# First-chunk schedule of the ternary FFN kernel: order of sums, transposes and threshold steps, slot order of the down-weight loads, split of sums over two engines, threshold arithmetic

A Trainium2 kernel in raw Bass, reviewed for correctness before it was run.

## The reference

~~~python
import numpy as np
import jax
import jax.numpy as jnp
def _softmax(x, axis=-1):
    return jax.nn.softmax(x, axis=axis)
def _gelu(x):
    return jax.nn.gelu(x, approximate=True)
def _silu(x):
    return jax.nn.silu(x)
def _sigmoid(x):
    return jax.nn.sigmoid(x)
def _layernorm(x, axis=-1, eps=1e-05):
    m = jnp.mean(x, axis=axis, keepdims=True)
    v = jnp.var(x, axis=axis, keepdims=True)
    return (x - m) / jnp.sqrt(v + eps)
def _scatter_add(tgt, idx, src, axis=0):
    return tgt.at[idx].add(src)
def _segment_sum(src, seg, n):
    return jax.ops.segment_sum(src, seg, n)
kernel_name = 'mk_adaln_ffn_d1_seqx_r4_18b7fc'
def setup_inputs(seed: int=0):
    np.random.seed(seed)
    _w = jnp.asarray
    def _rec_inputs():
        import jax
        import jax.numpy as jnp
        _rk = jax.random.key(seed)
        x = -0.000125 + 0.9999 * jax.random.normal(jax.random.fold_in(_rk, 1), (64, 64, 1024), jnp.float32)
        _lenS = 64 - jax.random.randint(jax.random.fold_in(_rk, 7), (64,), 0, max(1, 64 // 4) + 1, jnp.int32)
        _lenS2 = 64 - jax.random.randint(jax.random.fold_in(_rk, 8), (64,), 0, max(1, 64 // 4) + 1, jnp.int32)
        cond_128 = 0.0061147 + 1.02565 * jax.random.normal(jax.random.fold_in(_rk, 11), (64, 128), jnp.float32)
        return (x, cond_128)
    x, cond_128 = _rec_inputs()
    def _L0_cond_setup():
        import jax, jax.numpy as jnp
        import numpy as np
        K = 8
        T = 1.0
        D_EMBD = 128
        IN_C = 64
        OUT_C = 64
        BS = 32
        H = 1024
        HID = 128
        key = jax.random.key(seed)
        ks = jax.random.split(key, 10)
        s = lambda fan_in: 1.0 / np.sqrt(fan_in)
        return {'x': jax.random.normal(ks[0], (BS, IN_C, H), dtype=jnp.float32), 'embedding': jax.random.normal(ks[1], (BS, D_EMBD), dtype=jnp.float32), 'W0': jax.random.normal(ks[2], (D_EMBD, HID), dtype=jnp.float32) * s(D_EMBD), 'b0': jnp.zeros((HID,), dtype=jnp.float32), 'W1': jax.random.normal(ks[3], (HID, HID), dtype=jnp.float32) * s(HID), 'b1': jnp.zeros((HID,), dtype=jnp.float32), 'W2': jax.random.normal(ks[4], (HID, K), dtype=jnp.float32) * s(HID), 'b2': jnp.zeros((K,), dtype=jnp.float32), 'weight': jax.random.normal(ks[5], (K, OUT_C, IN_C, 1), dtype=jnp.float32) * s(IN_C), 'bias_k': jax.random.normal(ks[6], (K, OUT_C), dtype=jnp.float32) * 0.1}
    _L0_cond_all = _L0_cond_setup()
    _L0_cond_in = {k: v for k, v in _L0_cond_all.items() if k in ('W0', 'b0', 'W1', 'b1', 'W2', 'b2', 'weight', 'bias_k')}
    del _L0_cond_all
    def _L0_ffn_setup():
        import jax, jax.numpy as jnp
        import numpy as np
        EPS = 1e-05
        def _bitlinear(x, w):
            scale = jnp.mean(jnp.abs(w))
            q = jnp.round(jnp.clip(w / (scale + EPS), -1.0, 1.0))
            deq = q * scale
            return x @ deq.T
        key = jax.random.key(seed)
        k1, k2, k3, k4 = jax.random.split(key, 4)
        B, S, H, I = (4, 512, 1024, 2752)
        return {'hidden_states': jax.random.normal(k1, (B, S, H), dtype=jnp.float32), 'w_gate': jax.random.normal(k2, (I, H), dtype=jnp.float32) * 0.02, 'w_up': jax.random.normal(k3, (I, H), dtype=jnp.float32) * 0.02, 'w_down': jax.random.normal(k4, (H, I), dtype=jnp.float32) * 0.02}
    _L0_ffn_all = _L0_ffn_setup()
    _L0_ffn_in = {k: v for k, v in _L0_ffn_all.items() if k in ('w_gate', 'w_up', 'w_down')}
    del _L0_ffn_all
    return {'x': x, 'cond_128': cond_128, 'L0_cond_W0': _L0_cond_in['W0'], 'L0_cond_b0': _L0_cond_in['b0'], 'L0_cond_W1': _L0_cond_in['W1'], 'L0_cond_b1': _L0_cond_in['b1'], 'L0_cond_W2': _L0_cond_in['W2'], 'L0_cond_b2': _L0_cond_in['b2'], 'L0_cond_weight': _L0_cond_in['weight'], 'L0_cond_bias_k': _L0_cond_in['bias_k'], 'L0_ffn_w_gate': _L0_ffn_in['w_gate'], 'L0_ffn_w_up': _L0_ffn_in['w_up'], 'L0_ffn_w_down': _L0_ffn_in['w_down']}
def reference(x, cond_128, L0_cond_W0, L0_cond_b0, L0_cond_W1, L0_cond_b1, L0_cond_W2, L0_cond_b2, L0_cond_weight, L0_cond_bias_k, L0_ffn_w_gate, L0_ffn_w_up, L0_ffn_w_down):
    import jax
    import jax.numpy as jnp
    def _L0_cond_ref(x, embedding, W0, b0, W1, b1, W2, b2, weight, bias_k):
        import jax, jax.numpy as jnp
        import numpy as np
        K = 8
        T = 1.0
        D_EMBD = 128
        IN_C = 64
        OUT_C = 64
        BS = 32
        H = 1024
        HID = 128
        h = jax.nn.gelu(embedding @ W0 + b0, approximate=False)
        h = jax.nn.gelu(h @ W1 + b1, approximate=False)
        att = jax.nn.softmax((h @ W2 + b2) / T, axis=-1)
        agg_w = jnp.einsum('bk,koi->boi', att, weight[..., 0])
        agg_b = att @ bias_k
        out = jnp.einsum('boi,bih->boh', agg_w, x) + agg_b[:, :, None]
        return out
    def _L0_ffn_ref(hidden_states, w_gate, w_up, w_down):
        import jax, jax.numpy as jnp
        import numpy as np
        EPS = 1e-05
        def _bitlinear(x, w):
            scale = jnp.mean(jnp.abs(w))
            q = jnp.round(jnp.clip(w / (scale + EPS), -1.0, 1.0))
            deq = q * scale
            return x @ deq.T
        gate = _bitlinear(hidden_states, w_gate)
        up = _bitlinear(hidden_states, w_up)
        inter = gate * up
        out = _bitlinear(inter, w_down)
        return out
    x = x + _L0_ffn_ref(_L0_cond_ref(x, cond_128, L0_cond_W0, L0_cond_b0, L0_cond_W1, L0_cond_b1, L0_cond_W2, L0_cond_b2, L0_cond_weight, L0_cond_bias_k), L0_ffn_w_gate, L0_ffn_w_up, L0_ffn_w_down)
    return x
_drawn_inputs = setup_inputs
def setup_inputs(seed=0):
    import zlib
    import numpy as np
    out = dict(_drawn_inputs(seed))
    spreads = {'L0_cond_b0': (0.0, 0.8), 'L0_cond_b1': (0.0, 2.0), 'L0_cond_b2': (0.0, 2.0)}
    factors = {'cond_128': 7.162,
     'L0_cond_W0': 6.831,
     'L0_cond_W1': 6.348,
     'L0_cond_W2': 6.016,
     'L0_cond_weight': 2.848,
     'L0_cond_bias_k': 8.0,
     'L0_ffn_w_gate': 2.936,
     'L0_ffn_w_up': 2.809,
     'L0_ffn_w_down': 2.813}
    for name, (base, spread) in spreads.items():
        noise = np.random.default_rng([zlib.crc32(name.encode()), seed]).standard_normal(out[name].shape)
        drawn = base * np.exp(spread * noise) if base else spread * noise
        out[name] = jnp.asarray(drawn.astype(out[name].dtype))
    for name, factor in factors.items():
        out[name] = (out[name] * factor).astype(out[name].dtype)
    return out
~~~

## The kernel before

This version passed the check below.

Parts that the change does not touch are left out, as marked.

~~~python
import concourse.bass as bass
from concourse import mybir
from contextlib import ExitStack
def adaln_ternary_ffn(nc: bass.Bass, x, cond, w0, b0, w1, b1, w2, b2, wk, bias_k, w_gate, w_up, w_down, out):
    f32, bf16, f16, f8, i32 = (mybir.dt.float32, mybir.dt.bfloat16, mybir.dt.float16,
                               mybir.dt.float8e4, mybir.dt.int32)
    ALU, ACT, AX = mybir.AluOpType, mybir.ActivationFunctionType, mybir.AxisListType
    P = 128
    B, C, H = x.shape
    F = w_gate.shape[0]
    NK = wk.shape[0]
    EPS = 1e-5
    TOK = 512
    NT = TOK // P
    NC = B * C // TOK
    BC = TOK // C
    KH = H // P
    FT = F // P
    FR = F - FT * P
    assert FR == 64 and C == 64
    GU = 2 * FT + 1
    UP = FT + 1
    HB = H // TOK
    DN = NT * HB
    OO = P // NK
    OG = C // OO
    CT = 1024
    DP = -(-F // CT)
    L1_LOG = 14
    PROD = 2.0 ** -15
    EXPONENT = 0x7F800000
    NG, ND = FT + 1, KH * DP
    NQ = 2 * NG + ND
    tiles = []
    for w, order in ((w_gate, range(NG)), (w_up, [FT, *range(FT)])):
        for f in order:
            rows = min(P, F - f * P)
            tiles.append((w[f * P:f * P + rows, :], rows, H))
    for r in range(KH):
        for m in range(DP):
            cols = min(CT, F - m * CT)
            tiles.append((w_down[r * P:(r + 1) * P, m * CT:m * CT + cols], P, cols))
    SLOTS = ([("xr", t) for t in range(4)] + [("raw", 0)], [("wd", i) for i in range(5)],
             [("wu", i) for i in range(5)], [("inter", i) for i in range(3, 10)], [("ys", i) for i in range(4)])
    base, wd, wu, it, yy = SLOTS
    loads = []
    loads += [(n, True, True, s) for n, s in enumerate(wd + base + it + wu)]
    loads += [(NG + m, True, False, s) for m, s in zip((19, 20, 21), wd)]
    held = wd[3:] + base + wd[:3] + yy + [("prod", 0)] + it[3:]
    loads += [(NG + m, True, True, s) for m, s in zip([*range(4, 19), *range(4)], held)]
    loads += [(NG + m, False, True, s) for m, s in zip((19, 20, 21), held)]
    HOLD = 9
    loads += [(2 * NG + n, True, False, (base[1:] + wd[:3])[i % 7]) for i, n in enumerate(range(HOLD, ND))]
    last = base[1:] + yy + base[:1]
    loads += [(2 * NG + n, True, True, s) for n, s in enumerate(last)]
    loads += [(2 * NG + n, False, True, last[(n - HOLD) % HOLD]) for n in range(HOLD, ND)]
    def hidden(n):
        return n if n < NG else (n - 1) % NG
    summed = [e for e, (n, s, _, _) in enumerate(loads) if s]
    q_load = {n: e for e, (n, _, q, _) in enumerate(loads) if q}
    assert len(summed) == NQ and sorted(q_load) == list(range(NQ))
    FIRST = 2
    LATE = (NG - 3, NG - 1)
    on_act = [i >= FIRST and i not in LATE if i < NG else i % 4 != 1 if i < 2 * NG else i % 3 != 1 for i in range(NQ)]
    SCD = 3
    def sum_count(i):
        return on_act[i], sum(on_act[k] == on_act[i] for k in range(i + 1))
    order0 = [("T", 0)]
    nt, ns = 1, NG
    def extend(what, first, count):
        order0.extend((what, first + i) for i in range(count))
        return first + count
    for f in range(FT):
        order0.append(("G", f))
        ns = extend("S", ns, 1 if f == 0 else 2 if f < 9 else 3 if f == 9 else 2 if f == 10 else 0 if f < 15 else 2)
        nt = extend("T", nt, 2 if f < 10 or f % 3 else 1)
        if f == 10:
            nt -= 1
            order0.pop()
            order0.append(("M", 1))
    for u in range(UP):
        order0.append(("U", u))
        ns = extend("S", ns, 3 if u < 4 else 0)
        if u == 3:
            order0.append(("M", 2))
        nt = extend("T", nt, min(2 if u < 4 else 1 + u % 2, (2 * NG if u < 4 else NQ) - nt))
    assert nt == NQ and ns == NQ
    ctx = ExitStack()
    with ctx:
        def sb(name, shape, dt):
            return ctx.enter_context(nc.sbuf_tensor(name, shape, dt))
        def sem(name):
            return ctx.enter_context(nc.semaphore(name))
        wgT = sb("wgT", [P, KH, FT * P], f8)
        wuT = sb("wuT", [P, KH, FT * P], f8)
        wrT = sb("wrT", [P, KH, 2 * FR], f8)
        wdT = sb("wdT", [P, FT + 1, H], f8)
        inter = sb("inter", [P, FT, TOK], f32)
        inter_r = sb("inter_r", [P, TOK], f16)
        yp = sb("yp", [P, KH, 2, TOK], f16)
        ys = sb("ys", [P, KH, TOK], f32)
        xa = sb("xa", [P, NT, H], f32)
        xr = sb("xr", [P, NT, H], f32)
        aT = sb("aT", [P, B // 2, C], f32)
        ablk = sb("ablk", [P, NT, P], f32)
        bprod = sb("bprod", [NK, TOK], f32)
        bbc = sb("bbc", [P, TOK], f32)
# ... lines 108 to 110 left out
        ab = sb("ab", [P, 2, TOK], bf16)
        l1 = sb("l1", [P, TOK], bf16)
        p2 = sb("p2", [P, TOK], f32)
        p2b = l1[0:1, :]
        scl = bbc
        raw5 = sb("raw5", [P, CT], f32)
        NM = 4
        msk = sb("msk", [P, NM, CT], f8)
        gts = [ab[:, :, :].rearrange("p a n -> p (a n)"), bbc[:, :].bitcast(bf16)]
        junk = msk[:, :, :].rearrange("p m n -> p (m n)").bitcast(bf16)
        identb = sb("identb", [P, P], bf16)
        onesb = sb("onesb", [P, P], bf16)
        ones = sb("ones", [P, P], f32)
        attT = sb("attT", [NK, B], f32)
        biask = sb("biask", [NK, C], f32)
        wsum = sb("wsum", [P, ND], f32)
        tot = sb("tot", [P, 3], f32)
        mean = sb("mean", [P, 3], f32)
        den = sb("den", [P, 3], f32)
        thr = sb("thr", [P, 3], f32)
        nthr = sb("nthr", [P, 3], f32)
        kk = sb("kk", [P, 3], f32)
        p2t = sb("p2t", [P, NT], f32)
        osc = sb("osc", [P, NT], f32)
        def slot(which, i):
            if which == "xr":
                return xr[:, i, :]
            if which == "raw":
                return raw5[:, :]
            if which == "prod":
                return prod[:, :, :].rearrange("p a n -> p (a n)")
            if which == "inter":
                return inter[:, 2 * i:2 * i + 2, :].rearrange("p a n -> p (a n)")
            if which == "ys":
                return ys[:, 2 * i:2 * i + 2, :].rearrange("p a n -> p (a n)")
            w = {"wu": wuT, "wd": wdT}[which][:, :, :].rearrange("p a n -> p (a n)")
            return w[:, i * 4 * CT:(i + 1) * 4 * CT].bitcast(f32)
        def raw(e):
            n, _, _, s = loads[e]
            return slot(*s)[0:tiles[n][1], 0:tiles[n][2]]
        def part(f, i):
# ... lines 152 to 175 left out
        ps = [ctx.enter_context(nc.psum_tensor(f"ps{i}", [P, TOK], f32)) for i in range(8)]
        GUB, DNB, YB = ps[0:4], ps[4:6], ps[6:8]
        psb = [p[:, :].bitcast(bf16) for p in ps]
        ps8 = [p[:, :].bitcast(f8) for p in ps]
        def quantised(n):
            rows, cols = tiles[n][1:]
            src, buf = raw(q_load[n]), msk[0:rows, n % NM, :]
            both = cols // (2 * P) * 2 * P
            parts = [(src[:, 0:both].rearrange("p (i c) -> p i c", i=2),
                      buf[:, 0:both].rearrange("p (c i) -> p i c", i=2))]
            if cols > both:
                parts.append((src[:, both:cols], buf[:, both:2 * cols - both].rearrange("p (c i) -> p i c", i=2)[:, 0, :]))
            if n % 2 == 0:
                return [(x, y, y) for x, y in parts]
            gt = gts[n // 2 % 2][0:rows, :]
            gt = [gt[:, 0:both].rearrange("p (i c) -> p i c", i=2), gt[:, both:cols]]
            return [(x, y, z) for (x, z), y in zip(parts, gt)]
        s_cond = sem("s_cond")
        s_cond2 = sem("s_cond2")
        s_cond3 = sem("s_cond3")
        s_ident0 = sem("s_ident0")
        s_ident = sem("s_ident")
        s_pe = sem("s_pe")
        s_cv = sem("s_cv")
        s_ca = sem("s_ca")
        s_agg = sem("s_agg")
        s_aggv = sem("s_aggv")
        slots = sorted({s for _, _, _, s in loads})
        s_raw = {s: sem(f"s_raw_{s[0]}{s[1]}") for s in slots}
        s_sum_act = sem("s_sum_act")
        s_sum_dve = sem("s_sum_dve")
        s_tot = sem("s_tot")
        s_totm = sem("s_totm")
        s_mean, s_den, s_thr = sem("s_mean"), sem("s_den"), sem("s_thr")
        s_gt = sem("s_gt")
        s_gtv = sem("s_gtv")
        s_q = sem("s_q")
        s_t = sem("s_t")
        s_te = sem("s_te")
        s_x = sem("s_x")
        s_xr = sem("s_xr")
        s_ablk = sem("s_ablk")
        s_bprod = sem("s_bprod")
        s_bb = sem("s_bb")
        s_bbv = sem("s_bbv")
        s_y = sem("s_y")
        s_yv = sem("s_yv")
        s_abs = sem("s_abs")
        s_l1 = sem("s_l1")
        s_norm = sem("s_norm")
        s_pos = sem("s_pos")
        s_p2 = sem("s_p2")
# ... lines 228 to 252 left out
        def _(sp):
# ... lines 254 to 257 left out
            def load_x(c):
                sp.dma_start(xa[:, :, :], xt[bass.ds(c * NT, NT), :, :].rearrange("t p h -> p t h")).then_inc(s_x, 16)
            def store(c):
                for d in range(DN):
                    t, n = d // HB, d % HB
                    sp.wait_ge(s_o, DN * c + d + 1)
                    sp.dma_start(ot[c * NT + t, :, n * TOK:(n + 1) * TOK],
                                 xr[:, t, n * TOK:(n + 1) * TOK]).then_inc(s_st[t], 16)
            last_in = {}
            for e, (n, _, _, s) in enumerate(loads):
# ... lines 268 to 274 left out
                if s in last_in:
                    n0, _, quant, _ = loads[last_in[s]]
                    if quant:
                        sp.wait_ge(s_q, n0 + 1)
                    else:
                        act, count = sum_count(summed.index(last_in[s]))
                        sp.wait_ge(s_sum_act if act else s_sum_dve, count)
                elif s[0] == "ys":
                    sp.wait_ge(s_yhi, KH)
                    sp.wait_ge(s_ylo, KH)
                last_in[s] = e
                sp.dma_start(raw(e), tiles[n][0]).then_inc(s_raw[s], 16)
            sp.wait_ge(s_xr, NT)
            sp.wait_ge(s_y, KH)
            load_x(1)
            store(0)
            with sp.Fori(1, NC - 1) as c:
                sp.wait_ge(s_xr, NT * c + NT)
                sp.wait_ge(s_y, KH * c + KH)
                load_x(c + 1)
# ... lines 295 to 298 left out
        def raw_arrived(eng, e):
            s = loads[e][3]
            eng.wait_ge(s_raw[s], 16 * sum(x[3] == s for x in loads[:e + 1]))
        @block.gpsimd
        def _(pool):
# ... lines 304 to 313 left out
            def next_chunk(c):
                nc.gpsimd.tensor_tensor(
                    bprod[:, :].rearrange("k (b o) -> k b o", o=C),
                    attT[:, bass.ds(c * BC, BC)].unsqueeze(2).broadcast_to([NK, BC, C]),
                    biask[:, :].unsqueeze(1).broadcast_to([NK, BC, C]), ALU.mult).then_inc(s_bprod, 1)
                for h in range(2):
                    if h == 0:
# ... lines 321 to 326 left out
                    nc.gpsimd.tensor_copy(ablk[h * C:(h + 1) * C, :, h * C:(h + 1) * C],
                                          aT[h * C:(h + 1) * C, bass.ds(c * NT, NT), :]).then_inc(s_ablk, 1)
            pool.wait_ge(s_cv, 8)
            pool.wait_ge(s_cond3, 48)
# ... lines 331 to 333 left out
            for k in range(SCD, KH):
                nc.gpsimd.tensor_tensor(ys[:, k, :], ys[:, k, :], scl[:, :], ALU.mult).then_inc(s_yscp, 1)
            for n in range(1, NQ, 2):
                m = min(n // NG, 2)
                raw_arrived(pool, q_load[n])
                pool.wait_ge(s_thr, m + 1)
                if n >= 4:
                    pool.wait_ge(s_q, n - 3)
                elif n == 3:
                    pool.wait_ge(s_ysc, SCD)
                    pool.wait_ge(s_yscp, KH - SCD)
                rows, cols = tiles[n][1:]
                nc.gpsimd.tensor_scalar(gts[n // 2 % 2][0:rows, 0:cols], raw(q_load[n]),
                                        thr[0:rows, m:m + 1], None, ALU.is_gt).then_inc(s_gt, 1)
            def chunk(c):
                pool.wait_ge(s_y, KH * c + KH)
# ... lines 350 to 355 left out
        def _(pe):
# ... lines 357 to 385 left out
            def conv(c, k):
# ... lines 387 to 393 left out
                for t in range(NT):
                    last = mm(YB[k % 2][:, t * P:(t + 1) * P], xa[:, t, k * P:(k + 1) * P], ablk[:, t, :])
                last.then_inc(s_y, 1)
            def norms(c):
                pe.wait_ge(s_l1, KH * (c + 1))
                mm(YB[0][:, :], onesb[:, :], l1[:, :]).then_inc(s_norm, 1)
            def norms_T(c):
                pe.wait_ge(s_p2b, c + 1)
                for t in range(NT):
                    last = mm(YB[1][:, t:t + 1], p2b[0:1, t * P:(t + 1) * P], onesb[0:1, 0:1])
                last.then_inc(s_p2T, 1)
            def total(m):
                pe.wait_ge(s_tot, m + 1)
                pe.wait_ge(s_sum_act, sum(on_act[:(NG, 2 * NG, NQ)[m]]))
                if m == 0:
                    pe.wait_ge(s_pos, 1)
                else:
                    pe.wait_ge(s_mean, m)
                mm(YB[0][:, 0:1], ones[:, :], tot[:, m:m + 1]).then_inc(s_totm, 1)
            def transpose(n):
                rows, cols = tiles[n][1:]
                pe.wait_ge(s_q, n + 1)
                if n >= 2:
                    pe.wait_ge(s_te, n - 1)
# ... lines 418 to 421 left out
                for q in range(0, width, P):
                    w = min(P, width - q)
                    last = nc.tensor.transpose(bank[0:w, q:q + rows], buf[:, q:q + w], identb[0:rows, 0:rows])
                last.then_inc(s_t, 1)
            def waited(c):
                if not isinstance(c, int):
                    pe.sem_inc(s_turn_pe, 1)
            def group(c, j):
                if j < 4:
                    if not (isinstance(c, int) and c == 0):
                        pe.wait_ge(s_uv, UP * c)
                elif j - 4 < FT:
                    pe.wait_ge(s_gv, FT * c + j - 3)
                else:
                    pe.wait_ge(s_uv, UP * c + j - 3 - FT)
                waited(c)
                for k in range(KH):
# ... lines 439 to 447 left out
                    for i in range(2):
                        last = mm(GUB[j % 4][:, :], w, yp[:, k, i, :], start=(k + i == 0), stop=(k == KH - 1 and i == 1))
                last.then_inc(s_gu, 1)
            def down(c, d):
                t, n = d // HB, d % HB
                if d >= 2:
                    pe.wait_ge(s_o, DN * c + d - 1)
                elif isinstance(c, int) and c == 0:
                    pe.wait_ge(s_te, NQ)
                else:
                    pe.wait_ge(s_o, DN * c)
                cols = slice(n * TOK, (n + 1) * TOK)
                if d == 0:
                    pe.wait_ge(s_ulo, UP * c + 1)
                waited(c)
                mm(DNB[d % 2][:, :], inter_r[:, t * P:(t + 1) * P], wdT[:, FT, cols], start=True, stop=False)
                for f in range(FT):
                    if d == 0:
                        pe.wait_ge(s_ulo, UP * c + f + 2)
                        waited(c)
                    for i in range(2):
                        last = mm(DNB[d % 2][:, :], part(f, i)[:, t * P:(t + 1) * P], wdT[:, f, cols],
                                  start=False, stop=(f == FT - 1 and i == 1))
                last.then_inc(s_dn, 1)
            def downs(c, more):
                for d in range(DN):
                    down(c, d)
                    if more and d == 0:
                        norms(c + 1)
                    if more and d == 1:
                        norms_T(c + 1)
            agg_b(0)
            for k in range(KH):
                conv(0, k)
            norms(0)
            norms_T(0)
            total(0)
            for what, n in order0:
                if what == "T":
                    transpose(n)
                elif what == "M":
                    total(n)
                elif what == "G":
                    if n == 0:
                        pe.wait_ge(s_te, 1)
                    else:
                        pe.wait_ge(s_te, n + 1)
                    group(0, n)
                elif what == "U":
                    pe.wait_ge(s_te, NG + n + 1)
                    group(0, FT + n)
            agg_b(1)
            for k in range(KH):
                conv(1, k)
            downs(0, True)
            def chunk(c, more):
                for j in range(GU):
                    group(c, j)
                    if more and j == UP + 9:
                        agg_b(c + 1)
                    if more and j - UP - 11 in range(KH):
                        conv(c + 1, j - UP - 11)
                downs(c, more)
            with pe.Fori(1, NC - 1) as c:
                chunk(c, True)
            chunk(NC - 1, False)
        @block.scalar
        def _(act):
            def magnitudes(c, k):
                act.wait_ge(s_yv, KH * c + k + 1)
                if k >= 2:
                    act.wait_ge(s_l1, KH * c + k - 1)
                elif not (isinstance(c, int) and c == 0):
                    act.wait_ge(s_l1, KH * c)
                nc.scalar.activation(ab[:, k % 2, :], ys[:, k, :], ACT.Abs).then_inc(s_abs, 1)
            def hi_y(c, k):
                if isinstance(c, int) and c == 0 and k >= SCD:
                    act.wait_ge(s_yscp, k - SCD + 1)
                else:
                    act.wait_ge(s_ysc, KH * c + k + 1 - (0 if isinstance(c, int) and c == 0 else KH - SCD))
                nc.scalar.copy(yp[:, k, 0, :], ys[:, k, :]).then_inc(s_yhi, 1)
            def residual(c, t):
                act.wait_ge(s_x, 16 * (c + 1))
                if isinstance(c, int) and c == 0:
                    act.wait_ge(s_q, NQ)
                else:
                    act.wait_ge(s_st[t], 16 * HB * c)
                nc.scalar.copy(xr[:, t, :], xa[:, t, :]).then_inc(s_xr, 1)
            def raw_sum(i):
                e = summed[i]
                n = loads[e][0]
                rows, col = tiles[n][1], hidden(n) if n < 2 * NG else n - 2 * NG
                if i == NG or i == 2 * NG:
                    act.wait_ge(s_tot, i // NG)
                raw_arrived(act, e)
                a, bufs = sum_count(i)[1], 2 if i < NG else 1
                if a > bufs:
                    act.wait_ge(s_sum_act, a - bufs)
                dst = junk[:, a % 2 * CT:(a % 2 + 1) * CT] if i < NG else g_r[:, :].bitcast(bf16)
                nc.scalar.activation(dst[0:rows, 0:tiles[n][2]], raw(e), ACT.Abs,
                                     accum_out=wsum[0:rows, col:col + 1]).then_inc(s_sum_act, 1)
            act.wait_ge(s_pe, 2)
            nc.scalar.activation(h1, ps[1][:, 0:B], ACT.Gelu, bias=b0_sb).then_inc(s_ca, 1)
            act.wait_ge(s_pe, 3)
            nc.scalar.activation(h2, ps[2][:, 0:B], ACT.Gelu, bias=b1_sb).then_inc(s_ca, 1)
            act.wait_ge(s_cv, 3)
            nc.scalar.activation(ex, lg, ACT.Exp, bias=nmx, accum_out=esum).then_inc(s_ca, 1)
            for n in range(FIRST, FIRST + 2):
                raw_sum(n)
            def copy_T(n):
                act.wait_ge(s_t, n + 1)
                bank = ps8[4 + n % 2]
                pairs = bank[:, 0:KH * P].rearrange("p (q f i) -> p i q f", f=P, i=2)
# ... lines 561 to 575 left out
                if f0 + nf == FT:
                    nc.scalar.copy(wdT[:, FT - 1, r * P:(r + 1) * P], pairs[:, 0, nf // 2, :], saturate=False)
                    for h in range(2):
                        last = nc.scalar.copy(wdT[h * FR:(h + 1) * FR, FT, r * P:(r + 1) * P],
                                              pairs[0:FR, 0, nf // 2 + 1, :], saturate=False)
                last.then_inc(s_te, 1)
            for n in range(FIRST + 2, NG - 3):
                raw_sum(n)
# ... lines 584 to 593 left out
            def gate(c, f):
                act.wait_ge(s_gu, GU * c + f + 1)
                if f == 0 and not (isinstance(c, int) and c == 0):
                    act.wait_ge(s_dn, DN * c)
                if isinstance(c, int) and c == 0:
                    for n, e in q_load.items():
                        if loads[e][3] == ("inter", f // 2):
                            act.wait_ge(s_q, n + 1)
                nc.scalar.copy(inter[:, f, :], GUB[f % 4][:, :]).then_inc(s_gv, 1)
            def up(c, u):
                if u == 0:
                    act.wait_ge(s_gu, GU * c + FT + 1)
                    if isinstance(c, int) and c == 0:
                        before = [n for what, n in order0[:order0.index(("U", 0))] if what == "S"]
                        act.wait_ge(s_sum_act, sum(on_act[:max(before) + 1]))
                    nc.scalar.copy(g_r[C:P, :], GUB[FT % 4][0:C, :]).then_inc(s_gr, 1)
                    act.wait_ge(s_uv, UP * c + 1)
                    nc.scalar.copy(hi_r[C:P, :], prod[C:P, 0, :]).then_inc(s_hir, 1)
                    nc.scalar.copy(inter_r[0:C, :], prod[C:P, 0, :]).then_inc(s_uhi, 1)
                else:
                    act.wait_ge(s_uv, UP * c + u + 1)
                    nc.scalar.copy(part(u - 1, 0), prod[:, u % 2, :]).then_inc(s_uhi, 1)
            for what, n in order0:
                if what == "T" and n:
                    copy_T(n)
                elif what == "G":
                    gate(0, n)
                elif what == "U":
                    up(0, n)
                    if n >= UP - NT - 2 and n < UP - 2:
                        residual(0, n - UP + NT + 2)
                elif what == "S" and on_act[n]:
                    raw_sum(n)
            for k in range(KH):
                magnitudes(1, k)
            for k in range(KH):
                hi_y(1, k)
            def chunk(c, more):
                for f in range(FT):
                    gate(c, f)
                    if f - 4 in range(NT):
                        residual(c, f - 4)
                for u in range(UP):
                    up(c, u)
                    if more and u - 12 in range(KH):
                        magnitudes(c + 1, u - 12)
                if more:
                    for k in range(KH):
                        hi_y(c + 1, k)
            with act.Fori(1, NC - 1) as c:
                chunk(c, True)
            chunk(NC - 1, False)
        @block.vector
        def _(dve):
            V = nc.vector
            def raw_sum(i):
                e = summed[i]
                n = loads[e][0]
                rows, col = tiles[n][1], hidden(n) if n < 2 * NG else n - 2 * NG
                raw_arrived(dve, e)
# ... lines 654 to 659 left out
            dve.wait_ge(s_pe, 4)
            V.tensor_tensor(lg, ps[3][0:B, 0:NK], b2_sb, ALU.add).then_inc(s_cv, 1)
            dve.wait_ge(s_cv, 2)
            V.tensor_reduce(nmx, lg, AX.X, ALU.max, negate=True).then_inc(s_cv, 1)
            dve.wait_ge(s_ca, 3)
            V.reciprocal(rsum, esum).then_inc(s_cv, 1)
            dve.wait_ge(s_cv, 4)
            V.tensor_scalar(att, ex, rsum, None, ALU.mult).then_inc(s_cv, 1)
            V.tensor_reduce(mask, ident.rearrange("p (k o) -> p o k", o=OO), AX.X, ALU.add).then_inc(s_cv, 1)
            dve.wait_ge(s_cv, 5)
            V.tensor_copy(attr.rearrange("b (k o) -> b k o", o=OO),
# ... lines 671 to 676 left out
            for h in range(2):
                V.tensor_tensor(attd[:, h, :, :],
                                attrT[:, h * B // 2:(h + 1) * B // 2].unsqueeze(1).broadcast_to([P, OO, B // 2]),
                                mask.unsqueeze(2).broadcast_to([P, OO, B // 2]), ALU.mult).then_inc(s_cv, 1)
            for h in range(2):
                for g in range(OG):
# ... lines 683 to 688 left out
            def conv(c, k):
                dve.wait_ge(s_y, KH * c + k + 1)
                if k == 0:
                    dve.wait_ge(s_bbv, c + 1)
                    if not (isinstance(c, int) and c == 0):
                        dve.wait_ge(s_yhi, KH * c)
                        dve.wait_ge(s_ylo, KH * c)
                V.tensor_tensor(ys[:, k, :], YB[k % 2][:, :], bbc[:, :], ALU.add).then_inc(s_yv, 1)
                if k >= 1:
                    add_l1(c, k - 1)
                if k == KH - 1:
                    add_l1(c, k)
            def add_l1(c, k):
# ... lines 702 to 706 left out
                else:
                    dve.wait_ge(s_l1, KH * c + k)
                    V.tensor_tensor(l1[:, :], l1[:, :], ab[:, k % 2, :], ALU.add).then_inc(s_l1, 1)
            def scales(c):
                dve.wait_ge(s_norm, c + 1)
                V.tensor_scalar(p2[:, :], YB[0][:, :], 2.0 ** -60, None, ALU.max).then_inc(s_pos, 1)
                dve.wait_ge(s_pos, c + 1)
                V.tensor_scalar(p2[:, :].bitcast(i32), p2[:, :].bitcast(i32), EXPONENT, None,
                                ALU.bitwise_and).then_inc(s_p2, 1)
                dve.wait_ge(s_p2, c + 1)
                V.tensor_scalar(scl[:, :].bitcast(i32), p2[:, :].bitcast(i32), -1.0,
                                float((2 * 127 + L1_LOG) << 23), ALU.mult, ALU.add).then_inc(s_scl, 1)
                V.tensor_copy(p2b[:, :], p2[0:1, :]).then_inc(s_p2b, 1)
                dve.wait_ge(s_scl, c + 1)
            def scale_y(c, k):
                V.tensor_tensor(ys[:, k, :], ys[:, k, :], scl[:, :], ALU.mult).then_inc(s_ysc, 1)
            def split_y(c, k):
                dve.wait_ge(s_yhi, KH * c + k + 1)
                V.tensor_tensor(yp[:, k, 1, :], ys[:, k, :], yp[:, k, 0, :], ALU.subtract).then_inc(s_ylo, 1)
            def out_scales(c):
                dve.wait_ge(s_p2T, c + 1)
                V.tensor_copy(p2t[:, :], YB[1][:, 0:NT]).then_inc(s_p2v, 1)
            def out_scales2(c):
                dve.wait_ge(s_p2v, c + 1)
                dve.wait_ge(s_kk, 3)
                V.scalar_tensor_tensor(osc[:, :], p2t[:, :], kk[:, 2:3], p2t[:, :],
                                       ALU.mult, ALU.mult).then_inc(s_osc, 1)
            def threshold(m, n):
                i = (NG, 2 * NG, NQ)[m]
                dve.wait_ge(s_sum_act, sum(on_act[:i]))
                dve.wait_ge(s_sum_dve, i - sum(on_act[:i]))
                V.tensor_reduce(tot[:, m:m + 1], wsum[:, 0:n], AX.X, ALU.add).then_inc(s_tot, 1)
                dve.wait_ge(s_totm, m + 1)
                V.tensor_scalar(mean[:, m:m + 1], YB[0][:, 0:1], 1.0 / (F * H), None, ALU.mult).then_inc(s_mean, 1)
                dve.wait_ge(s_mean, m + 1)
                V.tensor_scalar(den[:, m:m + 1], mean[:, m:m + 1], EPS, None, ALU.add).then_inc(s_den, 1)
                dve.wait_ge(s_den, m + 1)
                V.tensor_scalar(nthr[:, m:m + 1], den[:, m:m + 1], -0.5, None, ALU.mult)
                V.tensor_scalar(thr[:, m:m + 1], den[:, m:m + 1], 0.5, None, ALU.mult).then_inc(s_thr, 1)
                dve.wait_ge(s_thr, m + 1)
            def quantise(n):
                m, e = min(n // NG, 2), q_load[n]
                rows = tiles[n][1]
                if n % 2 == 0:
                    raw_arrived(dve, e)
                    if n >= NM:
                        dve.wait_ge(s_t, n - NM + 1)
                    for src, gt, _ in quantised(n):
                        last = V.tensor_scalar(gt, src, thr[0:rows, m:m + 1], None, ALU.is_gt, saturate=False)
                    last.then_inc(s_gtv, 1)
                    dve.wait_ge(s_gtv, n // 2 + 1)
                else:
                    dve.wait_ge(s_gt, (n + 1) // 2)
                    if n >= NM:
                        dve.wait_ge(s_t, n - NM + 1)
                for src, gt, dst in quantised(n):
                    last = V.scalar_tensor_tensor(dst, src, nthr[0:rows, m:m + 1], gt, ALU.is_lt, ALU.subtract,
                                                  saturate=False)
                last.then_inc(s_q, 1)
            def product(c, u):
                dve.wait_ge(s_gu, GU * c + FT + u + 1)
                if u >= 2:
                    dve.wait_ge(s_uhi, UP * c + u - 1)
                    dve.wait_ge(s_ulo, UP * c + u - 1)
                elif not (isinstance(c, int) and c == 0):
                    dve.wait_ge(s_uhi, UP * c)
                    dve.wait_ge(s_ulo, UP * c)
                bank = GUB[(FT + u) % 4]
                if u == 0:
                    dve.wait_ge(s_gr, c + 1)
                    V.scalar_tensor_tensor(prod[C:P, 0, :], bank[C:P, :], PROD, g_r[C:P, :],
                                           ALU.mult, ALU.mult).then_inc(s_uv, 1)
                else:
                    dve.wait_ge(s_gv, FT * c + u)
                    V.scalar_tensor_tensor(prod[:, u % 2, :], bank[:, :], PROD, inter[:, u - 1, :],
                                           ALU.mult, ALU.mult).then_inc(s_uv, 1)
            def split(c, u):
                if u == 0:
                    dve.wait_ge(s_hir, c + 1)
                    dve.wait_ge(s_uhi, UP * c + 1)
                    if not (isinstance(c, int) and c == 0):
                        dve.wait_ge(s_dn, DN * c)
                    V.tensor_tensor(inter_r[C:P, :], prod[C:P, 0, :], hi_r[C:P, :], ALU.subtract).then_inc(s_ulo, 1)
                else:
                    dve.wait_ge(s_uhi, UP * c + u + 1)
                    V.tensor_tensor(part(u - 1, 1), prod[:, u % 2, :], part(u - 1, 0),
                                    ALU.subtract).then_inc(s_ulo, 1)
            def output(c, d):
                t, n = d // HB, d % HB
                dve.wait_ge(s_dn, DN * c + d + 1)
                if n == 0:
                    dve.wait_ge(s_xr, NT * c + t + 1)
                cols = slice(n * TOK, (n + 1) * TOK)
                V.scalar_tensor_tensor(xr[:, t, cols], DNB[d % 2][:, :], osc[:, t:t + 1], xr[:, t, cols],
                                       ALU.mult, ALU.add).then_inc(s_o, 1)
            agg_b(0)
            for k in range(KH):
                conv(0, k)
            scales(0)
            for k in range(SCD):
                scale_y(0, k)
            raw_sum(LATE[0])
            for k in range(2):
                split_y(0, k)
            raw_sum(LATE[1])
            threshold(0, NG)
            split_y(0, 2)
            quantise(0)
            for k in range(3, KH):
                split_y(0, k)
            out_scales(0)
            for n in range(1, NM):
                quantise(n)
            ends = (NG, 2 * NG, NQ)
            for what, n in order0:
                if what == "T" and n + NM not in range(ends[min(n // NG, 2)], ends[min(n // NG, 2)] + NM):
                    quantise(n + NM)
                if what == "S" and not on_act[n]:
                    raw_sum(n)
                if what == "M":
                    threshold(n, (NG, ND)[n - 1])
                    for i in range(NM):
                        quantise(n * NG + i)
                if what == "U":
                    product(0, n)
                    if n >= 1:
                        split(0, n - 1)
            split(0, UP - 1)
            V.tensor_scalar(kk[:, 0:1], mean[:, 0:1], -(2.0 ** -(2 * L1_LOG)) / PROD, None, ALU.mult).then_inc(s_kk, 1)
            dve.wait_ge(s_kk, 1)
            V.tensor_tensor(kk[:, 1:2], kk[:, 0:1], mean[:, 1:2], ALU.mult).then_inc(s_kk, 1)
            dve.wait_ge(s_kk, 2)
            V.tensor_tensor(kk[:, 2:3], kk[:, 1:2], mean[:, 2:3], ALU.mult).then_inc(s_kk, 1)
            out_scales2(0)
            agg_b(1)
            for k in range(KH):
                conv(1, k)
            def outputs(c, more):
                output(c, 0)
# ... lines 846 to 872 left out
_INS = ['x', 'cond_128', 'L0_cond_W0', 'L0_cond_b0', 'L0_cond_W1', 'L0_cond_b1', 'L0_cond_W2', 'L0_cond_b2',
        'L0_cond_weight', 'L0_cond_bias_k', 'L0_ffn_w_gate', 'L0_ffn_w_up', 'L0_ffn_w_down']
_OUTS = [((64, 64, 1024), 'float32')]
def kernel(**inputs):
# ... lines 877 to 882 left out
    for name in _INS:
        a = _np.ascontiguousarray(inputs[name])
        arrays[f"in_{name}_dram"] = a
        args.append(nc.dram_tensor(f"in_{name}_dram", a.shape, _mybir.dt.from_np(a.dtype), kind="ExternalInput").ap())
    for i, (shape, dtype) in enumerate(_OUTS):
        dt = _mybir.dt.from_np(_np.dtype(dtype))
        args.append(nc.dram_tensor(f"out_{i}_dram", shape, dt, kind="ExternalOutput").ap())
# ... lines 890 to 893 left out
~~~

## The change

The change tightens the first chunk, in which weights are summed, thresholded, quantised and transposed while gate and up matmuls run. The partition sum and the PE total become separate steps ("M" and "W"), so PE runs one more matmul group while the reduce finishes. The down-weight sums start one gate step earlier and lean more on VectorE towards the end. Down tiles go to the `ys` slots first, and the residual copies wait only for the last tile of their own `xr` row. The threshold loses one dependent instruction by fusing the EPS add with the ±0.5 multiply.

~~~diff
--- before.py
+++ after.py
@@ -50,9 +50,9 @@
     loads += [(NG + m, True, True, s) for m, s in zip([*range(4, 19), *range(4)], held)]
     loads += [(NG + m, False, True, s) for m, s in zip((19, 20, 21), held)]
     HOLD = 9
     loads += [(2 * NG + n, True, False, (base[1:] + wd[:3])[i % 7]) for i, n in enumerate(range(HOLD, ND))]
-    last = base[1:] + yy + base[:1]
+    last = yy + [base[4], base[3], base[1], base[2], base[0]]
     loads += [(2 * NG + n, True, True, s) for n, s in enumerate(last)]
     loads += [(2 * NG + n, False, True, last[(n - HOLD) % HOLD]) for n in range(HOLD, ND)]
     def hidden(n):
         return n if n < NG else (n - 1) % NG
@@ -60,9 +60,10 @@
     q_load = {n: e for e, (n, _, q, _) in enumerate(loads) if q}
     assert len(summed) == NQ and sorted(q_load) == list(range(NQ))
     FIRST = 2
     LATE = (NG - 3, NG - 1)
-    on_act = [i >= FIRST and i not in LATE if i < NG else i % 4 != 1 if i < 2 * NG else i % 3 != 1 for i in range(NQ)]
+    on_act = [i >= FIRST and i not in LATE if i < NG else i % 4 != 1 if i < 2 * NG else
+              i % 3 != 1 if i < 2 * NG + 12 else i % 3 == 1 for i in range(NQ)]
     SCD = 3
     def sum_count(i):
         return on_act[i], sum(on_act[k] == on_act[i] for k in range(i + 1))
     order0 = [("T", 0)]
@@ -71,20 +72,24 @@
         order0.extend((what, first + i) for i in range(count))
         return first + count
     for f in range(FT):
         order0.append(("G", f))
-        ns = extend("S", ns, 1 if f == 0 else 2 if f < 9 else 3 if f == 9 else 2 if f == 10 else 0 if f < 15 else 2)
-        nt = extend("T", nt, 2 if f < 10 or f % 3 else 1)
+        ns = extend("S", ns, 1 if f == 0 else 2 if f < 9 else 3 if f == 9 else 2 if f == 10 else 0 if f < 14 else 2)
         if f == 10:
-            nt -= 1
-            order0.pop()
             order0.append(("M", 1))
+            nt = extend("T", nt, 1)
+        elif f == 11:
+            order0.append(("W", 1))
+        else:
+            nt = extend("T", nt, 2)
     for u in range(UP):
         order0.append(("U", u))
-        ns = extend("S", ns, 3 if u < 4 else 0)
+        ns = extend("S", ns, min(4, NQ - ns))
+        if u == 2:
+            order0.append(("M", 2))
         if u == 3:
-            order0.append(("M", 2))
-        nt = extend("T", nt, min(2 if u < 4 else 1 + u % 2, (2 * NG if u < 4 else NQ) - nt))
+            order0.append(("W", 2))
+        nt = extend("T", nt, min(1 if u < 4 else 1 + u % 2, (2 * NG if u < 4 else NQ) - nt))
     assert nt == NQ and ns == NQ
     ctx = ExitStack()
     with ctx:
         def sb(name, shape, dt):
@@ -125,9 +130,8 @@
         biask = sb("biask", [NK, C], f32)
         wsum = sb("wsum", [P, ND], f32)
         tot = sb("tot", [P, 3], f32)
         mean = sb("mean", [P, 3], f32)
-        den = sb("den", [P, 3], f32)
         thr = sb("thr", [P, 3], f32)
         nthr = sb("nthr", [P, 3], f32)
         kk = sb("kk", [P, 3], f32)
         p2t = sb("p2t", [P, NT], f32)
@@ -205,9 +209,9 @@
         s_sum_act = sem("s_sum_act")
         s_sum_dve = sem("s_sum_dve")
         s_tot = sem("s_tot")
         s_totm = sem("s_totm")
-        s_mean, s_den, s_thr = sem("s_mean"), sem("s_den"), sem("s_thr")
+        s_mean, s_thr = sem("s_mean"), sem("s_thr")
         s_gt = sem("s_gt")
         s_gtv = sem("s_gtv")
         s_q = sem("s_q")
         s_t = sem("s_t")
@@ -484,9 +488,9 @@
             total(0)
             for what, n in order0:
                 if what == "T":
                     transpose(n)
-                elif what == "M":
+                elif what == "W":
                     total(n)
                 elif what == "G":
                     if n == 0:
                         pe.wait_ge(s_te, 1)
@@ -528,9 +532,9 @@
                 nc.scalar.copy(yp[:, k, 0, :], ys[:, k, :]).then_inc(s_yhi, 1)
             def residual(c, t):
                 act.wait_ge(s_x, 16 * (c + 1))
                 if isinstance(c, int) and c == 0:
-                    act.wait_ge(s_q, NQ)
+                    act.wait_ge(s_q, 1 + max(n for n, e in q_load.items() if loads[e][3] == ("xr", t)))
                 else:
                     act.wait_ge(s_st[t], 16 * HB * c)
                 nc.scalar.copy(xr[:, t, :], xa[:, t, :]).then_inc(s_xr, 1)
             def raw_sum(i):
@@ -619,10 +623,10 @@
                 elif what == "G":
                     gate(0, n)
                 elif what == "U":
                     up(0, n)
-                    if n >= UP - NT - 2 and n < UP - 2:
-                        residual(0, n - UP + NT + 2)
+                    if n - 15 in range(NT):
+                        residual(0, n - 15)
                 elif what == "S" and on_act[n]:
                     raw_sum(n)
             for k in range(KH):
                 magnitudes(1, k)
@@ -730,20 +734,19 @@
                 dve.wait_ge(s_p2v, c + 1)
                 dve.wait_ge(s_kk, 3)
                 V.scalar_tensor_tensor(osc[:, :], p2t[:, :], kk[:, 2:3], p2t[:, :],
                                        ALU.mult, ALU.mult).then_inc(s_osc, 1)
-            def threshold(m, n):
+            def partition_sums(m, n):
                 i = (NG, 2 * NG, NQ)[m]
                 dve.wait_ge(s_sum_act, sum(on_act[:i]))
                 dve.wait_ge(s_sum_dve, i - sum(on_act[:i]))
                 V.tensor_reduce(tot[:, m:m + 1], wsum[:, 0:n], AX.X, ALU.add).then_inc(s_tot, 1)
+            def threshold(m):
                 dve.wait_ge(s_totm, m + 1)
                 V.tensor_scalar(mean[:, m:m + 1], YB[0][:, 0:1], 1.0 / (F * H), None, ALU.mult).then_inc(s_mean, 1)
                 dve.wait_ge(s_mean, m + 1)
-                V.tensor_scalar(den[:, m:m + 1], mean[:, m:m + 1], EPS, None, ALU.add).then_inc(s_den, 1)
-                dve.wait_ge(s_den, m + 1)
-                V.tensor_scalar(nthr[:, m:m + 1], den[:, m:m + 1], -0.5, None, ALU.mult)
-                V.tensor_scalar(thr[:, m:m + 1], den[:, m:m + 1], 0.5, None, ALU.mult).then_inc(s_thr, 1)
+                V.tensor_scalar(nthr[:, m:m + 1], mean[:, m:m + 1], EPS, -0.5, ALU.add, ALU.mult)
+                V.tensor_scalar(thr[:, m:m + 1], mean[:, m:m + 1], EPS, 0.5, ALU.add, ALU.mult).then_inc(s_thr, 1)
                 dve.wait_ge(s_thr, m + 1)
             def quantise(n):
                 m, e = min(n // NG, 2), q_load[n]
                 rows = tiles[n][1]
@@ -808,10 +811,11 @@
             raw_sum(LATE[0])
             for k in range(2):
                 split_y(0, k)
             raw_sum(LATE[1])
-            threshold(0, NG)
+            partition_sums(0, NG)
             split_y(0, 2)
+            threshold(0)
             quantise(0)
             for k in range(3, KH):
                 split_y(0, k)
             out_scales(0)
@@ -823,9 +827,10 @@
                     quantise(n + NM)
                 if what == "S" and not on_act[n]:
                     raw_sum(n)
                 if what == "M":
-                    threshold(n, (NG, ND)[n - 1])
+                    partition_sums(n, (NG, ND)[n - 1])
+                    threshold(n)
                     for i in range(NM):
                         quantise(n * NG + i)
                 if what == "U":
                     product(0, n)
~~~

## The check

The check is the build for the chip, then a run in the instruction-level simulator with its race detector on. The run must end, and the outputs must be finite and agree with the reference within bounds. The ways it can end:

A. it passes
B. a data race: two accesses to the same memory (SBUF, PSUM or DRAM) that nothing orders, a PSUM bank conflict among them
C. a semaphore race: a wait that different increments can meet, or an increment or clear that is not ordered with a wait and can change what the wait sees
D. deadlock or hang: instructions wait on each other for ever, whether the build finds the cycle, the simulator stops, or the run times out
E. NaN or inf turns up in an output or on the way
F. wrong values: finite, but they differ from the reference by more than the check allows
G. a read of memory that was never written or still holds another tile's data, or an access out of bounds
H. the build refuses the kernel: no space, an operand or instruction that the hardware rules do not allow, or a check of the builder such as low-precision accumulation
I. the chip stops the program with an error

## The review, before the run

Constants: NG=22, ND=24, NQ=68, FT=21, UP=22, NM=4.

**New order0.**
- Sums: S22..S43 finish by f=10. S44,S45 are at f=14, S46,S47 at f=15, S48,S49 at f=16, up to S57 at f=20. S58..S67 are at u=0..2.
- Transposes: T21 is at f=10 and none at f=11. Then come two per step: T22,T23 at f=12, T28,T29 at f=15, T30,T31 at f=16.
- Both asserts hold (nt=68, ns=68). Within a step the order is G, S, T.

**Raw slots, SP against VectorE (least trusted).**
- SP refills a slot only after `sp.wait_ge(s_q, n0 + 1)` for its previous quantised tile.
- Sums 44..50 are down tiles 53..59, in xr1, xr2, xr3, raw0, wd0, wd1, wd2. Those slots last held up tiles 29..35 (`held`, m=7..13). So S(44+j) needs quantise(29+j).
- VectorE runs `quantise(n + NM)` at T n. Before the S entries of step f=14+a it has quantised through 29+2a. The second sum of that step needs 30+2a, which comes only after it in order0.
- This is harmless when that sum is on ScalarE, as S45 and S47 are: VectorE passes on to the quantise.
- S49 has `49 % 3 == 1` and 49 < 56, so it is on VectorE. It reads tile 58 in wd1, which last held tile 34.
- SP therefore waits for s_q ≥ 35. VectorE has finished quantise(33) at T29, so s_q = 34.
- VectorE at f=16 meets S49 first, and `raw_arrived(dve, e)` waits for s_raw_wd1 ≥ 64 (tiles 1, 42, 34, 58). quantise(34) belongs to T30, after S49 in the same stream.
- SP waits for VectorE and VectorE waits for SP. Only `quantise` increments s_q. PE then stops at T34 (s_q ≥ 35), GpSimd at n=39 (s_q ≥ 36), and ScalarE soon after.
- In the old order S49 was at f=17, after T31, with quantise(35) done. The sums moved one step earlier while the f=11 transposes went away, which removed the slack.
- S46 on VectorE needs quantise(31), done at T27 in f=14, so it is safe.

**M1/W1.** VectorE waits for s_totm ≥ 2. PE reaches W1 after T21 (s_q ≥ 22, done) and G11 (s_gv ≥ 8). quantise(25) needs s_t ≥ 22, and T21 precedes W1. No cycle.

**M2/W2.** PE runs U3 (s_gv ≥ 21), then W2, then T43, which supplies the s_t ≥ 44 that quantise(47) wants. No cycle here taken alone.

**YB[0].** total(m) waits for s_pos or s_mean before overwriting the bank, and VectorE reads it only after s_totm. The transposes use ps[4] and ps[5]. Safe.

**residual(0,t).** The last quantised tiles on xr0..3 are 61, 59, 60, 67, so the waits are 62, 60, 61, 68. A GpSimd read of an odd tile is covered, since its s_q follows s_gt. Sum-only loads come earlier in each slot's chain. Safe.

**ys slots.** The last tiles there are 62..65, quantised before conv(1) writes ys. Safe.

**g_r junk.** `up(0,0)` waits for s_uv ≥ 1 before later ScalarE sums overwrite it. Safe.

**wsum reuse.** S22 and S44 are both on ScalarE and wait for s_tot. VectorE's own later sums follow its wait for `s_totm`, which PE raises after waiting for `s_tot`. Safe.

**Threshold numerics.** (mean+EPS)·±0.5 is the same arithmetic in one instruction. `den` has no user left in the shown code.

The hidden lines in the SP loop stand before the shown slot wait and do not remove it.

Chances: A 4%, B 2%, C 1%, D 90%, E 0.5%, F 1%, G 0.5%, H 0.5%, I 0.5%.

Forecast: D

## The result

The version deadlocked.

~~~text
DeadlockException: Deadlock detected!
simulate(): machine quiescent with 7 timeline(s) still parked — deadlock:
  core 0 I-1208: parked on SemWait { wait: SyncWait { sync_type: semaphore, id: 145, ant_name: Some("s_q"), wait_mode: sem_ge_imm, wait_value: Some(35), wait_reg: None }, receive_overhead_ns: 12 }
  core 0 I-149: parked on SemWait { wait: SyncWait { sync_type: semaphore, id: 145, ant_name: Some("s_q"), wait_mode: sem_ge_imm, wait_value: Some(35), wait_reg: None }, receive_overhead_ns: 0 }
  core 0 I-460: parked on SemWait { wait: SyncWait { sync_type: semaphore, id: 145, ant_name: Some("s_q"), wait_mode: sem_ge_imm, wait_value: Some(36), wait_reg: None }, receive_overhead_ns: 35 }
  core 0 I-463: parked on DeviceAcquire { device: Engine { engine: Pool, component: WAIT_STAGE }, role: OTHER, parts: DeviceParts { mask: 65535, mode: 0 } }
  core 0 I-5050: parked on SemWait { wait: SyncWait { sync_type: semaphore, id: 121, ant_name: Some("s_raw_wd2"), wait_mode: sem_ge_imm, wait_value: Some(64), wait_reg: None }, receive_overhead_ns: 4 }
  core 0 I-5944: parked on SemWait { wait: SyncWait { sync_type: semaphore, id: 120, ant_name: Some("s_raw_wd1"), wait_mode: sem_ge_imm, wait_value: Some(64), wait_reg: None }, receive_overhead_ns: 7 }
  core 0 I-5946: parked on DeviceAcquire { device: Engine { engine: DVE, component: WAIT_STAGE }, role: OTHER, parts: DeviceParts { mask: 65535, mode: 0 } }
  Core 0: DVE waits for SP, SP waits for DVE.
  The program has branches, so an instruction said to be still to come may never run.
  Core 0: DVE is stuck at I-5944 (TensorReduce, kernel.py:658): s_raw_wd1 (Sem120) is 48 and must be >= 64. SP I-149 (DMACopy, kernel.py:290) would add 16, but SP is stuck at it; 1 more instruction would add to it.
  Core 0: SP is stuck at I-149 (DMACopy, kernel.py:290): s_q (Sem145) is 34 and must be >= 35. DVE I-5949 (TensorScalarPtr, kernel.py:766) would add 1, but comes 3 instructions after I-5944, where DVE is stuck; 33 more instructions would add to it.
  Core 0: PE is stuck at I-1208 (EventSemaphore, just before kernel.py:428): s_q (Sem145) is 34 and must be >= 35. DVE I-5949 (TensorScalarPtr, kernel.py:766) would add 1, but comes 3 instructions after I-5944, where DVE is stuck; 33 more instructions would add to it.
  Core 0: PL is stuck at I-460 (TensorScalarPtr, kernel.py:350): s_q (Sem145) is 34 and must be >= 36. DVE I-5949 (TensorScalarPtr, kernel.py:766) would add 1, but comes 3 instructions after I-5944, where DVE is stuck; 33 more instructions would add to it.
[cut]
~~~

## The repair

A later version passed the same check. Against the failing version:

~~~diff
--- before.py
+++ after.py
@@ -67,26 +67,27 @@
     def sum_count(i):
         return on_act[i], sum(on_act[k] == on_act[i] for k in range(i + 1))
     order0 = [("T", 0)]
     nt, ns = 1, NG
     def extend(what, first, count):
         order0.extend((what, first + i) for i in range(count))
         return first + count
     for f in range(FT):
         order0.append(("G", f))
-        ns = extend("S", ns, 1 if f == 0 else 2 if f < 9 else 3 if f == 9 else 2 if f == 10 else 0 if f < 14 else 2)
+        if f < 11:
+            ns = extend("S", ns, 1 if f == 0 else 3 if f == 9 else 2)
         if f == 10:
             order0.append(("M", 1))
-            nt = extend("T", nt, 1)
         elif f == 11:
             order0.append(("W", 1))
-        else:
-            nt = extend("T", nt, 2)
+        nt = extend("T", nt, 1 if f == 10 else 0 if f == 11 else 2)
+        if f >= 15:
+            ns = extend("S", ns, 2)
     for u in range(UP):
         order0.append(("U", u))
         ns = extend("S", ns, min(4, NQ - ns))
         if u == 2:
             order0.append(("M", 2))
         if u == 3:
             order0.append(("W", 2))
         nt = extend("T", nt, min(1 if u < 4 else 1 + u % 2, (2 * NG if u < 4 else NQ) - nt))
     assert nt == NQ and ns == NQ
~~~

## Why

**The fault.** The line that causes it is the new schedule of sums, `0 if f < 14 else 2`, which was `0 if f < 15 else 2`. It starts the down-weight sums one gate step earlier. One VectorE sum then stands ahead of the quantise step that frees the slot its tile must be loaded into.

**The slot.** With NG = 22, the first four tiles that `wd1` receives are 1, 42, 34 and 58, in load order. Tile 58 is the sixth entry of the `range(HOLD, ND)` sum-only list, and it is entry 49 of `summed`. Since 49 < 56 and `49 % 3 == 1`, S49 runs on VectorE, as it did before the change.

**Code order on SP.** Before loading tile 58, SP finds that the previous load in `wd1` was tile 34, which is quantised from there. It therefore executes `sp.wait_ge(s_q, n0 + 1)` with value 35.

**Code order on VectorE.**
- Sums: S22 to S43 are emitted by f=10, S44 and S45 at f=14, S46 and S47 at f=15, S48 and S49 at f=16.
- Transposes: T21 at f=10, none at f=11, then two per step, so f=15 ends with T29.
- VectorE runs `quantise(n + NM)` at T n, so it has finished quantise(33) and `s_q` is 34.
- At f=16 it meets S49 first. quantise(34) belongs to T30, which comes after S49 in the same step.

**The cycle.** S49 waits in `raw_arrived` for `s_raw_wd1` ≥ 64, the fourth load of `wd1`. That load waits on SP for `s_q` ≥ 35, and the increment that gives 35 is quantise(34), behind S49 on VectorE. The tool prints this: `s_raw_wd1 (Sem120) is 48 and must be >= 64`, `s_q (Sem145) is 34 and must be >= 35`, and the missing increment "comes 3 instructions after I-5944, where DVE is stuck".

The other waiters follow. PE stops at the wait of transpose(34). GpSimd stops at `pool.wait_ge(s_q, n - 3)` with value 36, so n = 39. The wait for `s_raw_wd2` ≥ 64 fits S50 on ScalarE, whose tile 59 is loaded after tile 58.

**Before the change.** S48 and S49 were at f=17 and f=16 ended with T31. quantise(35) was therefore already behind VectorE when it reached S49.

The new transpose counts are not the cause. The old order also ended f=15 with T29, so S49 at f=16 would have been stuck there too.

**The repair.** `if f >= 15:` with `ns = extend("S", ns, 2)` does two things. It restores the start at f=15, and it places the sums after the step's transposes. S48 and S49 now follow T33 at f=17, so VectorE has done quantise(37) and needs only quantise(34).

This cures the cycle, because the increment SP needs now precedes the sum that needs SP. By count, either half alone would also break this cycle: f=15 with sums first leaves quantise(35) done, and f=14 with sums after transposes does too. Neither half was run alone.

The remaining repair lines keep the failing version's counts: `if f < 11:` drops the zeros of f=11 to f=13, and the single T line gives 1, 0 and 2 as that version did. S56 and S57 move into u=0, and all sums still end by u=2, ahead of M2.

The `on_act` rule for i ≥ 56, the order in `last`, the residual waits, the M/W split and the fused threshold are untouched by the repair. They play no part in this cycle.

## On a chip

Yes, a chip would hang here too: the cycle lies in each engine's own program order and in semaphore values, not in a rule of the checker. This rests on the code and on the Trainium skill's page "Debugging Trainium Hangs", which names an unsatisfiable set of semaphore waits as a cause of kernel hangs; no chip run is shown.

## The review in hindsight

The review was right, with the engine pair and the numbers the tool later printed. The deciding step was to place both the stuck wait and the increment that SP needs in VectorE's stream: "VectorE at f=16 meets S49 first", and "quantise(34) belongs to T30, after S49 in the same stream". It also predicted where PE and GpSimd would stop, T34 and n=39, and both match the printed values 35 and 36.

One sentence is wrong in its cause: "The sums moved one step earlier while the f=11 transposes went away, which removed the slack." The lost pair at f=11 had been made up by f=15. The old counts 2, 1, 2, 2, 1 for f=11 to f=15 and the new counts 0, 2, 2, 2, 2 both add up to eight, so both orders end f=15 with T29. The earlier start of the sums was enough by itself. Adding up the old `2 if f < 10 or f % 3 else 1` would have shown it, and would have left the start of the sums as the cause.

## What to carry to other kernels

When a change moves work within an in-order engine's list, check every item that waits for a refilled buffer. Find the earlier user of that buffer, find which engine frees it, and confirm that the freeing step stands before the waiting step if both are on the same engine. Count with real tile numbers on both sides of the change: here one step of shift put the freeing quantise just after the sum. Moved work on another engine may be harmless, so work out which engine each item runs on.
